# A change to a kernel

A Trainium2 kernel in raw Bass for eight cores. Each change is traced through the code before it is run; then its result is given, and at the end why.

## The inputs

From the reference program:

~~~python
kernel_name = 'mk_conv_seq_d2_conv_nhwc256_r4_4aea4e'
~~~

The reference program's inputs, by name, type and shape, before any split over the cores:

~~~text
x: float32 [32, 56, 56, 64]
L0_conv_kernel: float32 [3, 3, 64]
L1_conv_afno_w1: float32 [2, 16, 4, 32]
L1_conv_afno_b1: float32 [2, 16, 32]
L1_conv_afno_w2: float32 [2, 16, 32, 4]
L1_conv_afno_b2: float32 [2, 16, 4]
L1_conv_wq: float32 [64, 64]
L1_conv_bq: float32 [64]
L1_conv_wk: float32 [64, 64]
L1_conv_bk: float32 [64]
L1_conv_wv: float32 [64, 64]
L1_conv_bv: float32 [64]
L1_conv_lnk_g: float32 [8, 8]
L1_conv_lnk_b: float32 [8, 8]
L1_conv_lnv_g: float32 [8, 8]
L1_conv_lnv_b: float32 [8, 8]
L1_conv_wo: float32 [64, 64]
L1_conv_bo: float32 [64]
L1_conv_w_up: float32 [512, 64]
L1_conv_b_up: float32 [512]
L1_conv_w_down: float32 [64, 512]
L1_conv_b_down: float32 [64]
L1_conv_n1_g: float32 [64]
L1_conv_n1_b: float32 [64]
L1_conv_n2_g: float32 [64]
L1_conv_n2_b: float32 [64]
L1_conv_n3_g: float32 [64]
L1_conv_n3_b: float32 [64]
~~~

## The kernel

This version passes the check below. Parts that the changes do not touch are left out, as marked.

~~~python
from contextlib import ExitStack
import numpy as np
import concourse.bass as bass
import concourse.mybir as mybir
F32 = mybir.dt.float32
I32 = mybir.dt.int32
ALU = mybir.AluOpType
ACT = mybir.ActivationFunctionType
AX_X = mybir.AxisListType.X
B, H, W, C = 32, 56, 56, 64
CORES = 8
BC = B // CORES
PAIRS = BC // 2
TOK = H * W
KW = W // 2 + 1
FREQ = KW * H
NB, EXP, HEADS = 16, 8, 8
BS, DH = C // NB, C // HEADS
# ... lines 19 to 21 left out
EPS, LAM = 1e-5, 0.01
P = 128
BANK = 512
T2 = 2 * W
NT = H // 2
CH = 8 * W
NCH = TOK // CH
QUARTERS = [(0, 7), (7, 7), (14, 7), (21, 8)]
ZT_ORDER = (0, 2, 1, 3, 4, 5, 6, 7)
KW_JOBS = [j for k, n in QUARTERS for j in ((k, 4), (k + 4, n - 4))]
assert sum(n for _, n in QUARTERS) == KW
STEPS = [(n, b) for n in range(len(QUARTERS)) for b in range(2)]
# ... lines 34 to 40 stand in the diff
KV_BANKS = (7, 0, 1, 2, 3, 4, 5)
VT_DVE = (1, 3)
LN1_FROM = NCH - 2
XT_BANK = 0
DOWN_BANKS = {False: (7, 6, 7, 6, 7, 0, 1), True: (7, 6, 7, 6, 7, 6, 7)}
UP_FIRST = [1, 2, 3, 4, 5, 6, 1, 2] + [3, 4, 5, 1, 2, 3, 4, 5]
def whole_chunks(final):
    return range(2, NCH if final else LN1_FROM)
def up_banks(final):
    down, banks = DOWN_BANKS[final], list(UP_FIRST)
    for c in whole_chunks(final):
        banks += [down[c - 1]] + [1 + (6 * (c - 2) + i) % 5 for i in range(6)] + [down[c]]
    return banks if final else banks + [4, 1, 2, 3, 4, 1, 2, 3] + [4, 1, 2, 3, 4, 7, 2, 3]
UP_BANKS = {final: up_banks(final) for final in (False, True)}
# ... lines 55 to 58 left out
NEXT_BANKS = (5, 6)
# ... lines 60 to 64 left out
DW = 2 * ZW
KP = (KW + 1) // 2
HS = 64
TAPS = [(dy, dx) for dy in range(3) for dx in range(3) if (dy, dx) != (1, 1)]
def constants():
# ... lines 70 to 96 left out
    def sum_to_first(n):
        rest, first = np.eye(n), np.zeros((n, n))
# ... lines 99 to 110 left out
def laid_out(w):
# ... lines 112 to 126 left out
    for n in range(NB):
        c, blk = n // 2, n % 2
        rows = slice(n * BS, (n + 1) * BS)
        cols = slice(n * BS - (c // 2) * 16, (n + 1) * BS - (c // 2) * 16)
# ... lines 131 to 174 left out
def build(nc, x, out, groups, places):
    ctx = ExitStack()
    with ctx:
        def sb(name, shape, dt=F32):
            return ctx.enter_context(nc.sbuf_tensor(name, shape, dt))
        stored = ctx.enter_context(nc.semaphore("stored"))
        sems = []
        def sem(name):
            s = ctx.enter_context(nc.semaphore(name))
            sems.append(s)
            return s
        big = sb("big", [P, 2 * 2 * UC * CH])
        used = groups["prep"].shape[1]
        group_sb = {"first": sb("first_w", list(groups["first"].shape)),
                    "second": sb("second_w", list(groups["second"].shape)), "kept": sb("kept_w", list(groups["kept"].shape)),
                    "prep": big[:, 0:used]}
        wt = {n: group_sb[group][0:shape[0], at:at + shape[1]] for n, (group, at, shape) in places.items()}
# ... lines 192 to 194 left out
        l1_w = sb("l1_w", [P, 2 * P])
        up_w = sb("up_w", [P, FF])
        col = {n: wt["w_cols"][:, i:i + 1] for i, n in enumerate(
            ["n1_g", "n1_b", "n2_g", "n2_b", "n3_g", "n3_b", "bq", "bk", "bv", "bo", "lnv_g", "lnv_b", "b_down"])}
        kv_w = sb("kv_w", [P, 2 * P])
        wo_v, wq_g, gc = sb("wo_v", [P, P]), sb("wq_g", [P, P]), sb("gc", [P, P])
        cb0, qb = sb("cb0", [P, 1]), sb("qb", [P, 1])
# ... lines 202 to 208 stand in the diff
        c1 = sb("c1", [P, NT * P])
        flat = sb("flat", [P, H * ZW])
        zw = flat[:, :].rearrange("p (k h r) -> p k h r", h=H, r=2)
        x3 = flat[:, 0:TOK]
        tk = sb("tk", [P, 2 * KP * P])
        tk_tile = tk[:, :].rearrange("p (t c) -> p t c", c=P)
        tk_part = tk[:, :].rearrange("p (k r c) -> p k r c", k=KP, c=P)
        parts = sb("parts", [P, 4 * FREQ])
        f_sb = parts[:, 0:2 * FREQ]
        f_mov = parts[:, 2 * FREQ:4 * FREQ].rearrange("p (b f) -> p b f", f=FREQ)
        ostage = sb("ostage", [P, TOK])
        diag = ostage[:, 0:(len(TAPS) + 1) * 32]
        u_sb = sb("u_sb", [P, U_SLOTS, CH])
        big = big[:, :].rearrange("p (n u t) -> p n u t", n=2, t=CH)
        f_hid = big
# ... lines 224 to 232 left out
        spec = sx[:, :].rearrange("p (b k h) -> p b k h", b=2, h=HS)
        vw = sx[:, 0:2 * FREQ].rearrange("p (h k r) -> p h k r", h=H, r=2)
        sq = sb("sq", [P, 2, BANK])
        over = sq
        ln_sum, ln_std, ln_rstd = (sb("ln_" + n, [P, NT * 2]) for n in ("sum", "std", "rstd"))
        kv_sum, kv_std = (sb("kv_" + n, [P, 2, BANK // DH]) for n in ("sum", "std"))
        tap_p = sb("tap_p", [P, (NCH - NEXT_DVE) * CH])
        kv_rstd = sb("kv_rstd", [P, 4, BANK // DH])
        eps, gelu_ready = sb("eps", [P, 1]), sb("gelu_ready", [P, 1])
        ln_half, ln_prod = sb("ln_half", [P, NT * 2]), sb("ln_prod", [P, NT * 2])
        kv_masked, kvt = sb("kv_masked", [P, P]), sb("kvt", [P, P])
        t1 = sb("t1", [P, P])
        mix = sb("mix", [P, P])
        ps = ctx.enter_context(nc.psum_tensor("ps", [P, 8, BANK], F32))
        first_in, second_in, mid_in, top_in, low_in, prep_in, kept_in = (sem(n) for n in (
            "first_in", "second_in", "mid_in", "top_in", "low_in", "prep_in", "kept_in"))
        diag_out, conv_mm, conv_act, conv_done, eps_set, cols_out = (sem(n) for n in (
            "diag_out", "conv_mm", "conv_act", "conv_done", "eps_set", "cols_out"))
        w_mm, w_act, w_sel, w_fold_mm, fold_out = (sem(n) for n in (
            "w_mm", "w_act", "w_sel", "w_fold_mm", "fold_out"))
        ln1_mm, ln1_sq, ln1_sum, ln1_std, ln1_rstd, x_norm, dw_mm, dw_out, x_kept, w_cols_out = (sem(n) for n in (
            "ln1_mm", "ln1_sq", "ln1_sum", "ln1_std", "ln1_rstd", "x_norm", "dw_mm", "dw_out", "x_kept", "w_cols_out"))
        x_in, next_done, next_tap, next_pool = (sem(n) for n in (
# ... lines 256 to 263 stand in the diff
            "x4_mm", "ln3_sq", "ln3_sum", "ln3_out", "ut_mm", "down_mm", "res_out", "o_out"))
        kv_mm, kc_out, kv_sqd, kv_summed, kv_stdd, kv_rstdd, k_hat, kv_acc = (sem(n) for n in (
            "kv_mm", "kc_out", "kv_sqd", "kv_summed", "kv_stdd", "kv_rstdd", "k_hat", "kv_acc"))
        dc_in, zw_ready, kvt_ready, kv_chain, t1_mm, t1_out, mix_mm, mix_ready = (sem(n) for n in (
            "dc_in", "zw_ready", "kvt_ready", "kv_chain", "t1_mm", "t1_out", "mix_mm", "mix_ready"))
        m_in = [[sem(f"m_in{n}_{b}") for b in range(2)] for n in range(len(QUARTERS))]
        def bank(b, n, parts=P):
            return ps[0:parts, b, 0:n]
        def quarter(n):
            k, m = QUARTERS[n]
            return slice(k * H, (k + m) * H)
        def st_pairs(g):
            return range(2 * g, min(2 * g + 2, KP))
        def moved(b, ri, cols):
            return f_mov[ri:P:2, b, cols], f_sb[b * C:(b + 1) * C, ri * FREQ + cols.start:ri * FREQ + cols.stop]
        def frequencies(g):
            first, n = KW_JOBS[g]
            return (f_sb.rearrange("p (r k h) -> p k r h", r=2, h=H)[:, first:first + n],
# ... lines 282 to 297 left out
        def st_copy(k):
            rows, o = pair_rows(k), (k % 2) * 2 * P
# ... lines 300 to 302 left out
        def wait_shared(eng, even, odd, job):
            if job % 2 == 0:
                eng.wait_ge(even, job // 2 + 1)
            else:
                eng.wait_ge(odd, job // 2 + 1)
        def tap_area(t, row, n):
# ... lines 309 to 311 left out
            rows = xin[:, :].rearrange("p (h w) -> p h w", w=W)
# ... lines 313 to 327 left out
        def conv_tap(dve, conv, i, row, n, done):
            to, before, src = tap_regions(conv, i, row, n)
            dve.scalar_tensor_tensor(to, src, tap_weight(i, row), before, ALU.mult, ALU.add).then_inc(done, 1)
# ... lines 331 to 333 left out
        def deviations(act, first, last, done):
            at = slice(first * 8, last * 8)
            act.activation(ln_std[0:T2, at], ln_sum[0:T2, at], ACT.Sqrt, bias=eps[0:T2, :]).then_inc(done, 1)
# ... lines 337 to 342 left out
        LN1_ORDER, LN1_BANKS = (6, 0, 1, 2, 3, 4, 5), (4, 5, 6, 0, 1, 2, 3)
        PREP_BANK, FOLD_BANK = 7, 4
# ... lines 345 to 347 left out
        def first_sync(sp):
            sp.dma_start(group_sb["first"][:, :], groups["first"]).then_inc(first_in, 16)
# ... lines 350 to 355 left out
        def first_gpsimd(pool):
# ... lines 357 to 359 left out
            pool.memset(spec[:, :, :, H:HS], 0.0)
            pool.wait_ge(second_in, 16)
            pool.tensor_tensor(y_b[:, :], col["b_down"], col["n3_b"], ALU.add)
            pool.tensor_scalar(dc_b[:, :], col["n1_b"], float(np.sqrt(W)), None, ALU.mult)
            pool.tensor_scalar(dc_s[:, :], col["n1_b"], float(np.sqrt(TOK)), None, ALU.mult)
# ... lines 365 to 370 stand in the diff
        def first_tensor(pe):
            def conv_taps(which):
                for t in which:
                    for c in range(4):
                        row = 8 * (PE_BLOCK + c)
# ... lines 376 to 381 left out
                        for r in range(4):
                            lanes = slice(32 * r, 32 * r + 32)
                            to = ps[32 * c:32 * c + 32, r, 0:CH].rearrange("p (h w) -> p h w", w=W)[:, r0:r1, c0:c1]
                            mm = pe.matmul(to, diag[lanes, (t + 1) * 32:(t + 2) * 32], src[lanes],
                                           start=(t < 0), stop=(t == len(TAPS) - 1))
                if t == len(TAPS) - 1:
                    mm.then_inc(conv_mm, 1)
            def centre_tiled():
                pe.wait_ge(prep_in, 16)
                pe.wait_ge(conv_act, 4)
                for s in range(4):
                    for r in range(4):
                        for c in range(4):
                            lanes = slice(32 * c, 32 * c + 32)
                            mm = pe.matmul(ps[0:T2, c, s * P:(s + 1) * P], conv_place(r)[lanes, s * T2:(s + 1) * T2],
                                           wt["k_centre4"][lanes, r * P:(r + 1) * P], start=(r == 0), stop=(r == 3))
                            if s == r == 3:
                                mm.then_inc(ln1_mm, 1)
            def centre(i):
                pe.wait_ge(second_in, 16)
                pe.wait_ge(conv_done, len(TAPS) * (1 if LN1_ORDER[i] == 6 else 2))
                for s in range(4):
                    t = 4 * LN1_ORDER[i] + s
                    mm = pe.matmul(ps[0:T2, LN1_BANKS[i], s * P:(s + 1) * P], x1[:, t * T2:(t + 1) * T2],
                                   wt["k_centre"][:, :], start=True, stop=True)
                mm.then_inc(ln1_mm, 1)
            def rows_dft(i):
                pe.wait_ge(x_norm, i + 1)
                pe.wait_ge(x_kept, i + 1)
                for s in range(4):
                    mm = pe.matmul(ps[:, LN1_BANKS[i], s * DW:(s + 1) * DW], tk_tile[0:T2, 4 * LN1_ORDER[i] + s, :],
                                   wt["k_dft_w"][:, :], start=True, stop=True)
                mm.then_inc(dw_mm, 1)
            def weight_products():
# ... lines 416 to 421 left out
                for u in range(UC):
                    mm = pe.matmul(ps[:, PREP_BANK, 3 * P + 3 + u:3 * P + 4 + u], wt["w_up"][:, u * P:(u + 1) * P],
                                   wt["w_n3_b0"][:, :], start=True, stop=True)
                mm.then_inc(w_mm, 1)
            def folded_weights():
                pe.wait_ge(w_act, 2)
                pe.wait_ge(w_sel, 2)
                pe.wait_ge(dw_out, LN1_BANKS.index(FOLD_BANK) + 1)
# ... lines 430 to 526 left out
        def first_vector(dve):
# ... lines 528 to 539 left out
            def weight_copies():
                biases = wt["w_cols"][:, KV_BIASES:KV_BIASES + 2]
                dve.wait_ge(w_mm, 1)
                dve.tensor_tensor(kvb_col[:, :], ps[:, PREP_BANK, 3 * P:3 * P + 2], biases, ALU.add).then_inc(w_cols_out, 1)
# ... lines 544 to 555 left out
            dve.tensor_tensor(diag[:, 32:].rearrange("p (t c) -> p t c", c=32),
                              wt["k_eye32"].unsqueeze(1).broadcast_to([P, len(TAPS), 32]),
                              wt["w_conv"].unsqueeze(2).broadcast_to([P, len(TAPS), 32]), ALU.mult).then_inc(diag_out, 1)
            dve.wait_ge(low_in, 16)
            for i, (row, n) in enumerate(DVE_ROWS):
                for t in range(len(TAPS)):
# ... lines 562 to 564 left out
                    if t or i:
                        dve.wait_ge(conv_done, i * len(TAPS) + t)
# ... lines 567 to 585 left out
            dve.tensor_copy(wo_v[:, :], ps[:, FOLD_BANK, 3 * P:4 * P])
            dve.scalar_tensor_tensor(wq_g[:, :], wt["k_image_first"][:, :], qb[:, :], ps[:, PREP_BANK, 0:P], ALU.mult, ALU.add)\
               .then_inc(fold_out, 1)
        gk, bk = wt["r_lnk_g"], wt["r_lnk_b"]
        def pair_programs(pair):
# ... lines 591 to 596 stand in the diff
            st_act, st_dve, vt_act, vt_dve, v_dve, v_pool = (sem(f"{n}_{pair}") for n in (
                "st_act", "st_dve", "vt_act", "vt_dve", "v_dve", "v_pool"))
            x4_kept, ln3_guess, ln3_rstd, u_act, u_dve, up_mm, gelu_out = (sem(f"{n}_{pair}") for n in (
                "x4_kept", "ln3_guess", "ln3_rstd", "u_act", "u_dve", "up_mm", "gelu_out"))
            def last_up(held, before):
                return before - banks[:before][::-1].index(held)
            def wait_values(eng, t):
                on_dve = sum(job <= t for job in VALUES_DVE)
                if t in VALUES_DVE:
# ... lines 606 to 614 stand in the diff
                if c in RELU_DVE[step]:
                    eng.wait_ge(relu_dve, on_dve)
                else:
                    eng.wait_ge(relu_act, job + 1 - on_dve)
            def wait_u(eng, c):
                if c < U_ACT:
                    eng.wait_ge(u_act, c + 1)
                else:
                    eng.wait_ge(u_dve, c + 1 - U_ACT)
            def wait_u_slot(eng, c):
                if c >= U_SLOTS:
                    eng.wait_ge(up_mm, 2 * UC * (c - U_SLOTS + 1))
                    eng.wait_ge(res_out, groups_done + c - U_SLOTS + 1)
            def ln1_product(pe, x1_next, g):
                if g == 0:
                    pe.wait_ge(next_done, len(TAPS))
                if g < 2:
                    pe.wait_ge(o_out, groups_done + LN1_FROM - 1)
                if g == NEXT_DVE:
                    pe.wait_ge(next_pool, len(TAPS))
                if g >= 2:
                    pe.wait_ge(next_out, g - 1)
                for s in range(4):
                    t = 4 * g + s
                    mm = pe.matmul(ps[0:T2, NEXT_BANKS[g % 2], s * P:(s + 1) * P], x1_next[:, t * T2:(t + 1) * T2],
                                   wt["k_centre"][:, :], start=True, stop=True)
                mm.then_inc(next_mm, 1)
# ... lines 642 to 656 left out
            DW_BANKS = (2, 3, 4, 7, 5)
            def row_transform(pe, g):
# ... lines 659 to 661 left out
                for s in range(4):
                    mm = pe.matmul(ps[:, DW_BANKS[g % 5], s * DW:(s + 1) * DW], tk_tile[0:T2, 4 * g + s, :],
                                   wt["k_dft_w"][:, :], start=True, stop=True)
                mm.then_inc(next_dw_mm, 1)
# ... lines 666 to 670 left out
            def pair_sync(sp):
                if not final:
                    sp.wait_ge(conv_mm, 1)
                    sp.wait_ge(conv_done, len(DVE_ROWS) * len(TAPS))
                    sp.dma_start(xin[:, :], x[pair + 1, :, :]).then_inc(x_in, 16)
                for n in range(len(QUARTERS)):
                    sp.wait_ge(f_act, n + 1)
                    sp.wait_ge(f_dve, n + 1)
                    for b in range(2):
                        for ri in range(2):
                            sp.dma_start(*moved(b, ri, quarter(n))).then_inc(m_in[n][b], 16)
                for c, n in STORES:
                    at = slice(c * CH, (c + n) * CH)
                    sp.wait_ge(o_out, groups_done + c + n)
                    sp.dma_start(out[pair, :, at], ostage[:, at]).then_inc(stored, 16)
            def pair_tensor(pe):
                pe.wait_ge(spectrum_copied, NT // 4)
                for g in ZT_ORDER:
                    first, n = KW_JOBS[g]
                    if pair > 0 and g == DOWN_BANKS[False][NCH - 1]:
                        pe.wait_ge(o_out, groups_done)
                    if pair == 0 and g == FOLD_BANK:
                        pe.wait_ge(fold_out, 1)
                    for i, k in enumerate(range(first, first + n)):
                        mm = pe.transpose(ps[0:T2, g, i * P:(i + 1) * P], flat[:, k * T2:(k + 1) * T2], eye[:, :])
                    mm.then_inc(zt_mm, 1)
                if pair == 0:
                    pe.wait_ge(kept_in, 16)
                for g, (first, n) in enumerate(KW_JOBS):
                    wait_shared(pe, zt_act, zt_dve, g)
                    for i, k in enumerate(range(first, first + n)):
                        mm = pe.matmul(ps[:, g, i * T2:(i + 1) * T2], tk_tile[0:T2, k, :],
                                       wt["k_dft_h"][:, :], start=True, stop=True)
                    mm.then_inc(dh_mm, 1)
                def layer1(step, sub):
                    n, b = STEPS[step]
                    cols = QUARTERS[n][1] * H
# ... lines 708 to 744 stand in the diff
                            o, at = ((k % 2) * 2 + b) * P, (b * KW + 2 * k) * HS
# ... lines 746 to 762 stand in the diff
                    wait_shared(pe, st_act, st_dve, 2 * part + 1)
                    last = [ks[-1] for _, ks, _ in inverse_banks(part)]
                    for i in range(4):
                        for ri, name in enumerate(("k_idft_re", "k_idft_im")):
                            for odd in range(2):
                                k = 8 * part + 2 * i + odd
                                if k < KW:
                                    rows = slice(odd * HS, odd * HS + H)
                                    mm = pe.matmul(ps[:, ST_BANKS[2 * part + odd], i * T2:(i + 1) * T2],
                                                   tk_part[rows, k // 2, ri, :], wt[name][rows, :],
                                                   start=(ri == 0), stop=(ri == 1))
                                    if ri == 1 and k in last:
                                        mm.then_inc(ih_mm, 1)
                pe.wait_ge(v_out, steps_done + 8)
                def rows_back(g):
                    for s in range(4):
                        t = 4 * g + s
                        mm = pe.matmul(ps[0:DW, g, s * P:(s + 1) * P], sx[:, t * DW:(t + 1) * DW], wt["k_centre"][:, :],
                                       start=True, stop=True)
                    mm.then_inc(vt_mm, 1)
                def image_rows(g):
                    if g in VT_DVE:
                        pe.wait_ge(vt_dve, VT_DVE.index(g) + 1)
# ... lines 786 to 789 left out
                def kv(t):
# ... lines 791 to 794 left out
                    for s in range(2):
                        at = (2 * t + s) * T2
                        mm = pe.matmul(ps[0:T2, held, s * 2 * P:(s + 1) * 2 * P], x3[:, at:at + T2],
                                       kv_w[:, :], start=True, stop=True)
                    mm.then_inc(kv_mm, 1)
# ... lines 800 to 802 left out
                def kv_products(t):
# ... lines 804 to 807 left out
                    for s in range(2):
                        mm = pe.matmul(bank(6, P + 2), vhat[0:T2, t % 3, s, :], khat[0:T2, t % 3, s, :],
                                       start=(t == 0 and s == 0), stop=(t == KV_JOBS - 1 and s == 1))
                    mm.then_inc(kv_acc, 1)
                for t in range(NT // 4 + 5):
# ... lines 813 to 816 left out
                    if t >= 5:
# ... lines 818 to 820 left out
                        for s in range(4):
                            mm = pe.transpose(ps[:, g, s * T2:(s + 1) * T2], tk_tile[0:T2, 4 * g + s, :],
                                              eye[0:T2, 0:T2])
                        mm.then_inc(x3_mm, 1)
# ... lines 825 to 840 left out
                def u_transposes(c):
# ... lines 842 to 844 left out
                    for s in range(4):
                        mm = pe.transpose(ps[:, XT_BANK, s * T2:(s + 1) * T2], tk_tile[0:T2, 4 * c + s, :],
# ... lines 847 to 849 left out
                for g in range(NT // 4):
                    for s in range(4):
                        mm = pe.matmul(ps[0:T2, g, s * P:(s + 1) * P], x3[:, (4 * g + s) * T2:(4 * g + s + 1) * T2], mix[:, :],
# ... lines 853 to 855 left out
                def up(c, jobs):
                    for j in jobs:
# ... lines 858 to 868 left out
                        rows = slice(b * C, (b + 1) * C)
                        pe.matmul(bank(banks[job], CH), up_w[rows, u * P:(u + 1) * P], u_sb[rows, c % U_SLOTS, :],
                                  start=True, stop=True).then_inc(up_mm, 1)
                def down(c, u):
# ... lines 873 to 880 left out
                    for b in range(2):
                        mm = pe.matmul(ps[b * C:(b + 1) * C, down_banks[c], 0:CH],
                                       wt["w_down"][:, u * C:(u + 1) * C], m_hid[:, c % 2, 2 * u + b, :],
                                       start=(u == 0), stop=(u == UC - 1))
                    if u == UC - 1:
                        mm.then_inc(down_mm, 1)
# ... lines 887 to 916 left out
                for u in range(UC if final else UC - 1):
                    down(NCH - 1, u)
                if not final:
# ... lines 920 to 924 left out
            def pair_scalar(act):
                for g in range(0, 8, 2):
                    first, n = KW_JOBS[g]
                    act.wait_ge(zt_mm, steps_done + ZT_ORDER.index(g) + 1)
                    act.activation(tk_tile[0:T2, first:first + n, :],
                                   bank(g, n * P, T2).rearrange("p (k c) -> p k c", c=P), ACT.Copy).then_inc(zt_act, 1)
                for g in range(0, 8, 2):
                    act.wait_ge(dh_mm, steps_done + g + 1)
# ... lines 933 to 966 stand in the diff
                    act.wait_ge(vt_mm, groups_done + g + 1)
                    act.activation(tk[0:DW, g * BANK:(g + 1) * BANK], bank(g, BANK, DW), ACT.Copy).then_inc(vt_act, 1)
                rows_copy(0)
                rows_copy(2)
                def kv_square(t):
# ... lines 972 to 1029 left out
                for c in range(NCH):
# ... lines 1031 to 1034 left out
                    for j in range(2 * UC):
                        job = c * 2 * UC + j
                        act.wait_ge(up_mm, job + 1)
                        act.activation(m_hid[:, c % 2, j, :], bank(banks[job], CH), ACT.Gelu,
                                       bias=up_b[:, j // 2:j // 2 + 1]).then_inc(gelu_out, 1)
# ... lines 1040 to 1042 left out
                if not final:
# ... lines 1044 to 1047 left out
            def pair_vector(dve):
                if pair == 0:
                    dve.wait_ge(cols_out, 1)
                for g in range(1, 8, 2):
                    first, n = KW_JOBS[g]
                    dve.wait_ge(zt_mm, steps_done + ZT_ORDER.index(g) + 1)
                    dve.tensor_copy(tk_tile[0:T2, first:first + n, :],
                                    bank(g, n * P, T2).rearrange("p (k c) -> p k c", c=P)).then_inc(zt_dve, 1)
                dve.wait_ge(dh_mm, steps_done + 1)
                dve.tensor_scalar(ps[:, 0, 0:1], ps[:, 0, 0:1], dc_s[:, :], None, ALU.add).then_inc(dc_in, 1)
                for g in range(1, 8, 2):
                    dve.wait_ge(dh_mm, steps_done + g + 1)
# ... lines 1060 to 1095 stand in the diff
                for part in range(4):
                    for i, (_, ks, held) in enumerate(inverse_banks(part)):
                        at = slice(ks[0], ks[-1] + 1, 2)
                        rows = vw[:, :, at, :].rearrange("p h k r -> p k h r")
                        dve.wait_ge(ih_mm, steps_done + 2 * part + i + 1)
                        dve.tensor_tensor(rows, bank(held, len(ks) * T2).rearrange("p (k h r) -> p k h r", h=H, r=2),
                                          zw[:, at, :, :], ALU.add).then_inc(v_out, 1)
# ... lines 1103 to 1105 left out
                def kv_squares_sum(t):
# ... lines 1107 to 1109 left out
                    dve.tensor_reduce(kv_sum[0:T2, t % 2, :],
                                      kv_sq[0:T2, t % 4, :].rearrange("p (n c) -> p n c", c=DH), AX_X, ALU.add)\
# ... lines 1112 to 1124 left out
                for t in range(NT // 4 + 2):
                    if t < len(VT_DVE):
                        rows_copy(VT_DVE[t])
                    if t < NT // 4:
                        dve.wait_ge(iw_mm, groups_done + t + 1)
                        dve.tensor_tensor(bank(t, BANK, T2), bank(t, BANK, T2), c1[0:T2, t * BANK:(t + 1) * BANK],
                                          ALU.add).then_inc(x2_out, 1)
# ... lines 1132 to 1158 left out
                dve.wait_ge(kv_chain, pair + 1)
                dve.scalar_tensor_tensor(kvt[:, :], bk[:, :], ps[:, 6, P:P + 1], kv_masked[:, :],
                                         ALU.mult, ALU.add).then_inc(kvt_ready, 1)
                dve.wait_ge(t1_mm, pair + 1)
                dve.tensor_copy(t1[:, :], bank(0, P)).then_inc(t1_out, 1)
                dve.wait_ge(mix_mm, pair + 1)
                dve.tensor_tensor(mix[:, :], bank(1, P), gc[:, :], ALU.add).then_inc(mix_ready, 1)
# ... lines 1166 to 1168 left out
                def ln3_inverses(batch):
                    first, last = LN3_BATCHES[batch]
                    at = slice(first * 8, last * 8)
                    half, y, prod = (a[0:T2, at] for a in (ln_half, ln_rstd, ln_prod))
                    guesses = batch * (2 + 3 * NEWTON_STEPS - 1)
                    dve.wait_ge(ln3_sum, groups_done + last)
                    dve.tensor_scalar(half, ln_sum[0:T2, at], EPS, -0.5, ALU.add, ALU.mult).then_inc(ln3_guess, 1)
                    dve.wait_ge(ln3_guess, guesses + 1)
                    dve.tensor_scalar(y.bitcast(I32), half.bitcast(I32), -0.5, float(0x5f3759df - 0x40400000),
                                      ALU.mult, ALU.add).then_inc(ln3_guess, 1)
                    for step in range(NEWTON_STEPS):
                        done = guesses + 2 + 3 * step
                        dve.wait_ge(ln3_guess, done)
                        dve.tensor_tensor(prod, half, y, ALU.mult).then_inc(ln3_guess, 1)
# ... lines 1183 to 1200 left out
                def output(c):
# ... lines 1202 to 1204 left out
                    dve.tensor_tensor(ostage[:, at], bank(down_banks[c], CH), ostage[:, at], ALU.add).then_inc(o_out, 1)
# ... lines 1206 to 1217 left out
                for c in range(NCH):
                    if U_ACT < c + 1 < NCH and (final or c not in whole_chunks(final)):
                        u_copy(c + 1)
                    if not final:
                        for t in range(taps_done, taps_done + NEXT_TAPS[c]):
                            if t == 0:
                                dve.wait_ge(x_in, 16)
# ... lines 1225 to 1227 left out
                            if c in whole_chunks(final) and t == taps_done:
                                u_copy(c + 1)
                        taps_done += NEXT_TAPS[c]
                    if c >= 1 and (final or c < LN1_FROM):
                        output(c - 1)
                    if not final:
# ... lines 1234 to 1238 left out
                if not final:
                    dve.wait_ge(next_std, 1)
                    inverses(dve, 0, NT // 4, next_rstd)
                    dve.wait_ge(next_rstd, 1)
                    for g in range(NT // 4):
# ... lines 1244 to 1254 stand in the diff
                            pool.wait_ge(next_pool, t)
# ... lines 1256 to 1261 stand in the diff
                        .then_inc(ones_out, 1)
                for t in range(KV_JOBS):
                    pool.wait_ge(kv_rstdd, jobs_done + t + 1)
                    pool.wait_ge(kc_out, jobs_done + t + 1)
                    if t >= 3:
# ... lines 1267 to 1272 left out
                def residual(c):
                    if c == 0 and pair > 0:
                        pool.wait_ge(stored, 16 * len(STORES) * pair)
                    wait_u(pool, c)
                    pool.tensor_scalar(ostage[:, c * CH:(c + 1) * CH], u_sb[:, c % U_SLOTS, :], col["n3_g"], y_b[:, :],
                                       ALU.mult, ALU.add).then_inc(res_out, 1)
# ... lines 1279 to 1284 left out
        with nc.Block() as block:
            @block.sync
            def _(sp):
# ... lines 1288 to 1292 left out
            def _(pe):
# ... lines 1294 to 1297 left out
            def _(act):
# ... lines 1299 to 1302 left out
            def _(dve):
# ... lines 1304 to 1307 left out
            def _(pool):
# ... lines 1309 to 1327 left out
~~~

## The check

Each version is built for the chip and then run in the instruction-level simulator with its race detector on. The run must end, and the outputs must be finite and agree with the reference within bounds. A version can fail by a data race, a semaphore race, a deadlock, NaN or inf, wrong values, a read of memory that it has not written, or a refusal by the build. The simulator fills memory that was never written with NaN and refuses most reads of bytes that still belong to an earlier tile.

## Change 1, to the kernel above

~~~diff
--- before.py
+++ after.py
@@ -34,7 +34,13 @@
 HC = 2 * NB * HID // P
 ROW_TILES = P // 32
 CHUNK_OF = [2 * (j % ROW_TILES) + j // ROW_TILES for j in range(HC)]
-ST_BANKS = [(len(STEPS) * HC + g) % 6 for g in range(6)] + [6, 7]
+LAST_STEP = len(STEPS) - 1
+def l1_bank(step, j):
+    return (step + j) % 8
+def l2_bank(step):
+    return l1_bank(step + 1, 0)
+ST_BANKS = [l1_bank(LAST_STEP, j) for j in range(2, HC)] + [l2_bank(LAST_STEP - 1), l2_bank(LAST_STEP)]
+POOL_TAPS_FIRST = 5
 UC = FF // P
 KV_JOBS = NT // 2
 KV_AHEAD, KV_LAG = 6, 6
@@ -202,7 +208,7 @@
         y_b = sb("y_b", [P, 1])
         kvb_col = sb("kvb_col", [P, 2])
         up_b = sb("up_b", [P, UC])
-        shrink_lo, over_b = sb("shrink_lo", [P, 1]), sb("over_b", [P, 1])
+        shrink_lo, over_b, plus_b = (sb(n, [P, 1]) for n in ("shrink_lo", "over_b", "plus_b"))
         dc_b, dc_s = sb("dc_b", [P, 1]), sb("dc_s", [P, 1])
         xin = sb("xin", [P, TOK])
         x1 = sb("x1", [P, TOK])
@@ -256,8 +262,8 @@
             "x_in", "next_done", "next_tap", "next_pool"))
         next_mm, next_out, next_sq, next_sum, next_std, next_rstd, next_norm, next_dw_mm, next_dw_out = (sem(n) for n in (
             "next_mm", "next_out", "next_sq", "next_sum", "next_std", "next_rstd", "next_norm", "next_dw_mm", "next_dw_out"))
-        zt_mm, dh_mm, over_out, spec_out, st_mm, ih_mm, v_out = (sem(n) for n in (
-            "zt_mm", "dh_mm", "over_out", "spec_out", "st_mm", "ih_mm", "v_out"))
+        zt_mm, dh_mm, over_out, over_last, below_out, spec_out, spec_last, st_mm, ih_mm, v_out = (sem(n) for n in (
+            "zt_mm", "dh_mm", "over_out", "over_last", "below_out", "spec_out", "spec_last", "st_mm", "ih_mm", "v_out"))
         vt_mm, iw_mm, x2_out, ln2_sq, ln2_sum, ln2_std, ln2_rstd, ln2_out, x3_mm, x3_out, ones_out = (sem(n) for n in (
             "vt_mm", "iw_mm", "x2_out", "ln2_sq", "ln2_sum", "ln2_std", "ln2_rstd", "ln2_out", "x3_mm", "x3_out", "ones_out"))
         x4_mm, ln3_sq, ln3_sum, ln3_out, ut_mm, down_mm, res_out, o_out = (sem(n) for n in (
@@ -365,6 +371,7 @@
             pool.wait_ge(kept_in, 16)
             pool.tensor_scalar(shrink_lo[:, :], wt["b_l2"][:, :], -1.0, -LAM, ALU.mult, ALU.add)
             pool.tensor_scalar(over_b[:, :], wt["b_l2"][:, :], -LAM, None, ALU.add)
+            pool.tensor_scalar(plus_b[:, :], wt["b_l2"][:, :], LAM, None, ALU.add)
             for n in ("r_lnk_g", "r_lnk_b"):
                 last = pool.tensor_tensor(wt[n][:, :], wt[n][:, :], wt["k_head_mask"][:, :], ALU.mult)
             last.then_inc(cols_out, 1)
@@ -591,6 +598,7 @@
             final = pair == PAIRS - 1
             banks, down_banks = UP_BANKS[final], DOWN_BANKS[final]
             groups_done, jobs_done, steps_done = pair * (NT // 4), pair * KV_JOBS, pair * len(STEPS)
+            shrunk = pair * LAST_STEP
             spectrum_copied = next_dw_out if pair else dw_out
             zt_act, zt_dve, f_act, f_dve, relu_act, relu_dve, l1_mm, l2_mm = (sem(f"{n}_{pair}") for n in (
                 "zt_act", "zt_dve", "f_act", "f_dve", "relu_act", "relu_dve", "l1_mm", "l2_mm"))
@@ -606,9 +614,9 @@
                     eng.wait_ge(v_dve, on_dve)
                 else:
                     eng.wait_ge(v_pool, t + 1 - on_dve)
-            def wait_hid_slot(eng, step, half):
+            def wait_hid_slot(eng, step):
                 if step >= 2:
-                    eng.wait_ge(l2_mm, 2 * (step - 2) + half + 1)
+                    eng.wait_ge(l2_mm, step - 1)
             def wait_relu(eng, job):
                 step, c = divmod(job, HC)
                 on_dve = sum(len(chunks) for chunks in RELU_DVE[:step]) + sum(d <= c for d in RELU_DVE[step])
@@ -708,37 +716,40 @@
                     if sub == 0:
                         pe.wait_ge(m_in[n][b], 32 * (pair + 1))
                     for g in range(ROW_TILES):
-                        job = step * HC + sub * ROW_TILES + g
-                        if job < 6:
-                            wait_shared(pe, f_act, f_dve, job)
+                        j = sub * ROW_TILES + g
+                        if step == 0:
+                            wait_shared(pe, f_act, f_dve, j)
+                        elif j < HC - 1:
+                            wait_relu(pe, (step - 1) * HC + j + 1)
+                        elif step == 1:
+                            wait_relu(pe, 0)
                         else:
-                            wait_relu(pe, job - 6)
+                            pe.wait_ge(below_out, shrunk + step - 1)
                         rows = slice(32 * g, 32 * g + 32)
-                        pe.matmul(bank(job % 6, cols), l1_w[rows, sub * P:(sub + 1) * P], f_mov[rows, b, quarter(n)],
+                        pe.matmul(bank(l1_bank(step, j), cols), l1_w[rows, sub * P:(sub + 1) * P], f_mov[rows, b, quarter(n)],
                                   start=True, stop=True).then_inc(l1_mm, 1)
                 def layer2(step, half):
                     cols = QUARTERS[STEPS[step][0]][1] * H
-                    if half == 0 and step < 2:
-                        wait_shared(pe, f_act, f_dve, 6 + step)
-                    elif half == 0:
-                        pe.wait_ge(spec_out, steps_done + step - 1)
+                    if half == 0 and step < LAST_STEP:
+                        wait_relu(pe, (step + 1) * HC)
                     for last in (2, 3):
                         wait_relu(pe, step * HC + half * ROW_TILES + last)
                     for q in range(ROW_TILES):
                         j = half * ROW_TILES + q
                         c = CHUNK_OF[j]
-                        mm = pe.matmul(ps[32 * q:32 * q + 32, 6 + step % 2, 0:cols],
+                        mm = pe.matmul(ps[32 * q:32 * q + 32, l2_bank(step), 0:cols],
                                        wt["w_l2"][:, c * 32:(c + 1) * 32], f_hid[:, step % 2, j, 0:cols],
                                        start=(half == 0), stop=(half == 1))
-                    mm.then_inc(l2_mm, 1)
+                    if half == 1:
+                        mm.then_inc(l2_mm, 1)
                 def spectrum_transposes(g):
                     if g < 6:
-                        job = len(STEPS) * HC - 6 + g
-                        wait_relu(pe, job)
-                        last = min(max(2 * k + 1 for k in st_pairs(g)), KW - 1)
-                        pe.wait_ge(spec_out, steps_done + max(i + 1 for i, (n, _) in enumerate(STEPS) if QUARTERS[n][0] <= last))
-                    else:
-                        pe.wait_ge(spec_out, steps_done + len(STEPS))
+                        wait_relu(pe, LAST_STEP * HC + 2 + g)
+                    last = min(max(2 * k + 1 for k in st_pairs(g)), KW - 1)
+                    steps = max(i + 1 for i, (n, _) in enumerate(STEPS) if QUARTERS[n][0] <= last)
+                    pe.wait_ge(spec_out, shrunk + min(steps, LAST_STEP))
+                    if steps > LAST_STEP:
+                        pe.wait_ge(spec_last, pair + 1)
                     for k in st_pairs(g):
                         n = pair_rows(k)
                         for b in range(2):
@@ -746,17 +757,14 @@
                             mm = pe.transpose(ps[0:n, ST_BANKS[g], o:o + P], sx[:, at:at + n], eye[:, :])
                     mm.then_inc(st_mm, 1)
                 for step in range(len(STEPS)):
-                    layer1(step, 0)
+                    for sub in range(2):
+                        layer1(step, sub)
                     if step >= 1:
-                        layer2(step - 1, 1)
-                    layer1(step, 1)
-                    if step == len(STEPS) - 1:
-                        for g in range(2):
-                            spectrum_transposes(g)
-                    layer2(step, 0)
-                spectrum_transposes(2)
-                layer2(len(STEPS) - 1, 1)
-                for g in range(3, 8):
+                        for half in range(2):
+                            layer2(step - 1, half)
+                for half in range(2):
+                    layer2(LAST_STEP, half)
+                for g in range(8):
                     spectrum_transposes(g)
                 for part in range(4):
                     wait_shared(pe, st_act, st_dve, 2 * part)
@@ -933,34 +941,38 @@
                     if g == 0:
                         act.wait_ge(dc_in, pair + 1)
                     act.activation(*frequencies(g), ACT.Copy).then_inc(f_act, 1)
-                def hidden(step, half):
+                def hidden(step):
                     cols = QUARTERS[STEPS[step][0]][1] * H
-                    wait_hid_slot(act, step, half)
-                    for c in range(half * ROW_TILES, (half + 1) * ROW_TILES):
+                    wait_hid_slot(act, step)
+                    for c in range(HC):
                         if c not in RELU_DVE[step]:
                             job = step * HC + c
                             act.wait_ge(l1_mm, job + 1)
-                            act.activation(f_hid[:, step % 2, c, 0:cols], bank(job % 6, cols), ACT.Relu,
+                            act.activation(f_hid[:, step % 2, c, 0:cols], bank(l1_bank(step, c), cols), ACT.Relu,
                                            bias=wt["b_l1"][:, CHUNK_OF[c]:CHUNK_OF[c] + 1]).then_inc(relu_act, 1)
                 def above(step):
-                    cols = QUARTERS[STEPS[step][0]][1] * H
-                    act.wait_ge(l2_mm, 2 * step + 2)
-                    if step >= 2:
-                        act.wait_ge(spec_out, steps_done + step - 1)
-                    act.activation(over[:, step % 2, 0:cols], bank(6 + step % 2, cols), ACT.Relu,
-                                   bias=over_b[:, :]).then_inc(over_out, 1)
+                    n, b = STEPS[step]
+                    first, count = QUARTERS[n]
+                    act.wait_ge(l2_mm, step + 1)
+                    if step < LAST_STEP:
+                        act.activation(spec[:, b, first:first + count, 0:H],
+                                       bank(l2_bank(step), count * H).rearrange("p (k h) -> p k h", h=H),
+                                       ACT.Identity, bias=plus_b[:, :]).then_inc(below_out, 1)
+                    else:
+                        act.wait_ge(spec_out, shrunk + step - 1)
+                        act.activation(over[:, step % 2, 0:count * H], bank(l2_bank(step), count * H), ACT.Relu,
+                                       bias=over_b[:, :]).then_inc(over_last, 1)
                 def spectrum_copies(g):
                     act.wait_ge(st_mm, steps_done + g + 1)
                     for k in st_pairs(g):
                         cp = act.activation(*st_copy(k), ACT.Copy)
                     cp.then_inc(st_act, 1)
                 for step in range(len(STEPS)):
-                    hidden(step, 0)
+                    hidden(step)
                     if step >= 1:
                         above(step - 1)
-                    hidden(step, 1)
+                above(LAST_STEP)
                 spectrum_copies(0)
-                above(len(STEPS) - 1)
                 for g in range(2, 8, 2):
                     spectrum_copies(g)
                 def rows_copy(g):
@@ -1060,36 +1072,43 @@
                     dve.tensor_copy(*frequencies(g)).then_inc(f_dve, 1)
                 dve.wait_ge(zt_mm, steps_done + 1)
                 dve.tensor_scalar(zw[:, 0, :, 0], zw[:, 0, :, 0], dc_b[:, :], None, ALU.add).then_inc(zw_ready, 1)
-                def hidden(step, half):
+                def hidden(step):
                     cols = QUARTERS[STEPS[step][0]][1] * H
-                    wait_hid_slot(dve, step, half)
-                    for c in range(half * ROW_TILES, (half + 1) * ROW_TILES):
+                    wait_hid_slot(dve, step)
+                    for c in range(HC):
                         if c in RELU_DVE[step]:
                             job = step * HC + c
                             dve.wait_ge(l1_mm, job + 1)
-                            dve.tensor_scalar(f_hid[:, step % 2, c, 0:cols], bank(job % 6, cols),
+                            dve.tensor_scalar(f_hid[:, step % 2, c, 0:cols], bank(l1_bank(step, c), cols),
                                               wt["b_l1"][:, CHUNK_OF[c]:CHUNK_OF[c] + 1], 0.0, ALU.add, ALU.max)\
                                .then_inc(relu_dve, 1)
-                def shrink(step):
+                def band(step):
                     n, b = STEPS[step]
                     first, count = QUARTERS[n]
+                    dve.wait_ge(below_out, shrunk + step + 1)
+                    if step >= 2:
+                        dve.wait_ge(spec_out, shrunk + step - 1)
+                    dve.tensor_scalar(over[:, step % 2, 0:count * H].rearrange("p (k h) -> p k h", h=H),
+                                      spec[:, b, first:first + count, 0:H], 0.0, 2 * LAM, ALU.max, ALU.min).then_inc(over_out, 1)
+                def shrink_last():
+                    n, b = STEPS[LAST_STEP]
+                    first, count = QUARTERS[n]
                     src, above = (a.rearrange("p (k h) -> p k h", h=H) for a in (
-                        bank(6 + step % 2, count * H), over[:, step % 2, 0:count * H]))
-                    dve.wait_ge(over_out, steps_done + step + 1)
+                        bank(l2_bank(LAST_STEP), count * H), over[:, LAST_STEP % 2, 0:count * H]))
+                    dve.wait_ge(over_last, pair + 1)
                     dve.scalar_tensor_tensor(spec[:, b, first:first + count, 0:H], src, shrink_lo[:, :], above,
-                                             ALU.subtract, ALU.min).then_inc(spec_out, 1)
+                                             ALU.subtract, ALU.min).then_inc(spec_last, 1)
                 def spectrum_copies(g):
                     dve.wait_ge(st_mm, steps_done + g + 1)
                     for k in st_pairs(g):
                         cp = dve.tensor_copy(*st_copy(k))
                     cp.then_inc(st_dve, 1)
                 for step in range(len(STEPS)):
-                    hidden(step, 0)
-                    hidden(step, 1)
+                    hidden(step)
                     if step >= 1:
-                        shrink(step - 1)
+                        band(step - 1)
+                shrink_last()
                 spectrum_copies(1)
-                shrink(len(STEPS) - 1)
                 for g in range(3, 8, 2):
                     spectrum_copies(g)
                 dve.wait_ge(zw_ready, pair + 1)
@@ -1244,11 +1263,9 @@
                         ln1_norm(dve, g)
                 output(NCH - 1)
             def pair_gpsimd(pool):
-                if not final:
+                def next_taps(taps):
                     rows = (8 * NEXT_DVE, H - 8 * NEXT_DVE)
-                    pool.wait_ge(x_in, 16)
-                    pool.wait_ge(ln1_mm, LN1_BANKS.index(0))
-                    for t in range(len(TAPS)):
+                    for t in taps:
                         to, before, src = tap_regions(x1, t, *rows)
                         product = tap_product(t, *rows, tap_p[:, :])
                         if t:
@@ -1256,6 +1273,19 @@
                         pool.tensor_scalar(product, src, tap_weight(t, rows[0]), None, ALU.mult).then_inc(next_tap, 1)
                         pool.wait_ge(next_tap, t + 1)
                         pool.tensor_tensor(to, before, product, ALU.add).then_inc(next_pool, 1)
+                if not final:
+                    pool.wait_ge(x_in, 16)
+                    pool.wait_ge(ln1_mm, LN1_BANKS.index(0))
+                    next_taps(range(POOL_TAPS_FIRST))
+                for step in range(LAST_STEP):
+                    n, b = STEPS[step]
+                    first, count = QUARTERS[n]
+                    part = spec[:, b, first:first + count, 0:H]
+                    pool.wait_ge(over_out, shrunk + step + 1)
+                    pool.tensor_tensor(part, part, over[:, step % 2, 0:count * H].rearrange("p (k h) -> p k h", h=H), ALU.subtract)\
+                        .then_inc(spec_out, 1)
+                if not final:
+                    next_taps(range(POOL_TAPS_FIRST, len(TAPS)))
                 for t in range(NT // 4):
                     pool.wait_ge(iw_mm, groups_done + t + 1)
                     pool.memset(tk[0:T2, t * BANK:(t + 1) * BANK].rearrange("p (n c) -> p n c", c=C)[:, :, 0:1], 1.0)\
~~~

### Trace

1. The diff in order.
- Constants: `LAST_STEP`, `l1_bank`, `l2_bank`, new `ST_BANKS`, `POOL_TAPS_FIRST = 5`.
- SBUF: `plus_b` [P,1] is added and written by Pool in `first_gpsimd`.
- Semaphores: `over_last`, `below_out`, `spec_last` are new. `shrunk = pair * LAST_STEP` becomes the base of the seven-per-pair counts.
- `wait_hid_slot`: `l2_mm` now counts once per step.
- PE: layer 1 rotates over eight banks, layer 2 reuses one of them, and all transposes follow layer 2.
- ACT: `above` writes `spec` (in `sx`) for steps 0..6 and `over` for step 7.
- DVE: `band` writes `over`, and `shrink_last` handles step 7.
- Pool: taps 0..4, seven subtractions, then taps 5..7.

2. Banks. `ST_BANKS` has eight entries for g = 0..7, so `range(2, HC)` gives six and HC = 8. Step 0 uses banks 0..7, step 1 banks 1..7,0, step 4 banks 4..7,0..3, step 7 banks 7,0..6. `l2_bank` is 1, 2, ..., 7, 0 for steps 0..7. `ST_BANKS` = [1,2,3,4,5,6,7,0].

3. Can layer 1 overwrite an unread bank? At step 0, `wait_shared(pe, f_act, f_dve, j)` covers all eight dh banks. At step s, j < 7 uses bank (s+j)%8, last held by (s-1, j+1), and the wait is `(step - 1) * HC + j + 1`. For s=4, j=2 that is job 27, bank 6, equal to (3+3)%8. At j=7, s=1, bank 0 held job 0, closed by `wait_relu(pe, 0)`. At j=7, s=4, bank 3 is `l2_bank(2)`; the wait is `below_out` >= shrunk+3, so `above(2)` has read it. At s=7 bank 6 is `l2_bank(5)`, and the wait of shrunk+6 covers `above(5)`. No reader is left out.

4. Layer 2. `layer2(s-1)` writes bank s%8, which held (s,0); `wait_relu(pe, (step + 1) * HC)` names that job. Step 7 skips this and writes bank 0, held by (7,1), job 57. Is that ReLU complete? Half 0 waits on jobs 58 and 59 before reading `f_hid` chunks 0..3. Chunk 1 is the output of job 57, so the bank is released by the same completion that the chunk read needs. The contents of `RELU_DVE` are left out; this coverage of chunks 0..3 by `last in (2, 3)` is a requirement of the operand read itself. Half 0 starts and half 1 accumulates, each q in its own quadrant. The Trainium skill says different column tiles may share a bank on disjoint partitions. Layer 1's four row tiles go to four different banks, as the skill requires of row tiles.

5. Hidden slots. `mm.then_inc(l2_mm, 1)` runs only at half 1. `hidden(2)` waits for 1, after layer2(0); `hidden(5)` for 4; `hidden(7)` for 6, after layer2(5). Slot step%2 is free each time.

6. Could the wider PE order deadlock? PE issues layer1(s), then layer2(s-1). layer2(s-1) needs relu (s,0), which needs `l2_mm` >= s-1, supplied by layer2(s-2) before layer1(s). layer1(s,7) needs above(s-2), which follows ACT's hidden(s-1) and needs layer2(s-2), already issued. ACT's above(s-1) follows hidden(s), whose jobs all come from layer1(s). DVE's band(s-1) needs above(s-1) and Pool subtraction s-3. Pool needs band in order. Pool's first five taps need `x_in`, whose SP waits are on first-phase semaphores, and `ln1_mm`. No cycle closes.

7. `over` slots. band(2) waits `spec_out` >= shrunk+1: Pool has read step 0. band(6) waits 5, covering steps 0..4. ACT's above(7) writes slot 1, last read by Pool's step 5; `act.wait_ge(spec_out, shrunk + step - 1)` is 6, steps 0..5. `shrink_last` waits `over_last`. `over` aliases `sq`; later ACT use follows `st_mm`, which PE raises only after transposes behind `spec_out` and `spec_last`. At pair 1, `band(0)` follows `below_out`, downstream of PE, ACT and pair 0's spectrum work.

8. `spec` ownership. ACT writes the slice, DVE reads it after `below_out`, and Pool modifies it after `over_out`, so Pool is behind both. Slices differ per step. Can ACT overwrite `vw` of pair 0, the same `sx`? PE's `rows_back` read it after `v_out`, ACT's row copies wait on `vt_mm`, and above(0) comes after pair 1's layer 2. Closed.

9. Transposes. g=0: last frequency 3, steps 2, wait 2. g=1: 7, steps 4. g=4: 19, steps 6. g=5: 23, steps 8, so `spec_out` 7 and `spec_last` pair+1. Banks 1..6 wait on jobs 58+g, matching (7, 2+g). Bank 7 was read by above(6), which precedes subtraction 6, and `spec_out` 7 covers it. Bank 0 was read by above(7) and `shrink_last`, both before `spec_last`. Pair 1 counts are 14 and 2, equal to totals raised. The inverse products wait for both copies before reusing the pair of banks; `inverse_banks` is left out.

10. Arithmetic, y = layer output plus bias. ACT: y+λ. DVE: clamp(y+λ, 0, 2λ) = clamp(y,-λ,λ)+λ. The difference is y - clamp(y,-λ,λ), the soft shrink; with λ=0.01, y=0.03 gives 0.04-0.02=0.02, y=0 gives 0.01-0.01=0, y=-0.03 gives -0.02-0=-0.02. Step 7 gives min(y+λ, relu(y-λ)), the same function.

11. `plus_b`: does ACT see it? Pool writes it before the `last` that raises `cols_out`. DVE waits `cols_out` before its `f_dve` copies, PE's step 0 waits `f_dve`, and above(0) waits `l2_mm`. One wait chain ties ACT to the bias. `ALU.add` with None matches the form of `over_b` beside it.

12. Operand legality. Pool touches only SBUF (`spec`, `over`), as the Trainium skill requires because GpSimd has no PSUM access. ACT reads PSUM [P, count, 56] and writes SBUF with an Identity function and pointer bias. DVE's band has one SBUF input. The largest width is 8*56=448, under 512. The added `plus_b` holds 4 bytes per partition. The printed semaphore declarations total 137.

13. Pool split. Taps 5..7 begin with `pool.wait_ge(next_pool, 5)`, already reached; each product raises `next_tap` and each add waits for it. Later readers wait for eight `next_pool`.

14. Nothing in steps 2 to 13 leaves an access unordered. The riskiest new access is layer 1's j=7 write over an unread layer 2 bank, closed by `pe.wait_ge(below_out, shrunk + step - 1)`; the next is above(7)'s slot write, closed by its `spec_out` wait. The residual risk lies in omitted bodies such as `inverse_banks`. The forecast is that the version passes.

Verdict before the run: it passes the check (chance of passing: 87 in 100).

### Result

The version passed the check. It also gave the right result on a Trainium2 chip.

## Why change 1 passed

A near version failed with a semaphore race:

~~~text
SemaphoreRace: Activation (I-2514) increments semaphore 144:over_out from 7 to 8 and is not ordered after Pool (I-4359)'s wait for it >= 7, which can be met by DVE (I-3495) (incremented it to 7) and also by this update: on hardware the wait may pass after either.
~~~

From that version to this one:

~~~diff
--- before.py
+++ after.py
@@ -263,6 +263,6 @@
         next_mm, next_out, next_sq, next_sum, next_std, next_rstd, next_norm, next_dw_mm, next_dw_out = (sem(n) for n in (
             "next_mm", "next_out", "next_sq", "next_sum", "next_std", "next_rstd", "next_norm", "next_dw_mm", "next_dw_out"))
-        zt_mm, dh_mm, over_out, below_out, spec_out, spec_last, st_mm, ih_mm, v_out = (sem(n) for n in (
-            "zt_mm", "dh_mm", "over_out", "below_out", "spec_out", "spec_last", "st_mm", "ih_mm", "v_out"))
+        zt_mm, dh_mm, over_out, over_last, below_out, spec_out, spec_last, st_mm, ih_mm, v_out = (sem(n) for n in (
+            "zt_mm", "dh_mm", "over_out", "over_last", "below_out", "spec_out", "spec_last", "st_mm", "ih_mm", "v_out"))
         vt_mm, iw_mm, x2_out, ln2_sq, ln2_sum, ln2_std, ln2_rstd, ln2_out, x3_mm, x3_out, ones_out = (sem(n) for n in (
             "vt_mm", "iw_mm", "x2_out", "ln2_sq", "ln2_sum", "ln2_std", "ln2_rstd", "ln2_out", "x3_mm", "x3_out", "ones_out"))
@@ -962,5 +962,5 @@
                         act.wait_ge(spec_out, shrunk + step - 1)
                         act.activation(over[:, step % 2, 0:count * H], bank(l2_bank(step), count * H), ACT.Relu,
-                                       bias=over_b[:, :]).then_inc(over_out, 1)
+                                       bias=over_b[:, :]).then_inc(over_last, 1)
                 def spectrum_copies(g):
                     act.wait_ge(st_mm, steps_done + g + 1)
@@ -1096,5 +1096,5 @@
                     src, above = (a.rearrange("p (k h) -> p k h", h=H) for a in (
                         bank(l2_bank(LAST_STEP), count * H), over[:, LAST_STEP % 2, 0:count * H]))
-                    dve.wait_ge(over_out, steps_done + LAST_STEP + 1)
+                    dve.wait_ge(over_last, pair + 1)
                     dve.scalar_tensor_tensor(spec[:, b, first:first + count, 0:H], src, shrink_lo[:, :], above,
                                              ALU.subtract, ALU.min).then_inc(spec_last, 1)
@@ -1282,5 +1282,5 @@
                     first, count = QUARTERS[n]
                     part = spec[:, b, first:first + count, 0:H]
-                    pool.wait_ge(over_out, steps_done + step + 1)
+                    pool.wait_ge(over_out, shrunk + step + 1)
                     pool.tensor_tensor(part, part, over[:, step % 2, 0:count * H].rearrange("p (k h) -> p k h", h=H), ALU.subtract)\
                         .then_inc(spec_out, 1)
~~~

The easiest place to break was the last step. `over` is written by DVE's `band` in steps 0 to 6 and by ACT's `above` in step 7. Pool's seventh subtraction must wait for `band(6)` alone.

In the near version ACT's step 7 also did `.then_inc(over_out, 1)`. It waits for `l2_mm` >= 8, which follows the step 7 ReLUs, and for `spec_out` >= `shrunk + step - 1`, which is 6 in pair 0. The second wait puts it after Pool's subtraction 5, and neither puts it after `band(6)` or Pool's wait for 7. On DVE `band(6)` stands behind `hidden(7)`, so layer 2 of step 7 can finish without it and no wait keeps ACT from incrementing first. Pool's wait for 7 can then pass before `band(6)` has written `over` slot 0. The message says this: "Activation (I-2514) increments" to 8, unordered after Pool's wait for >= 7, which DVE or "this update" can meet.

The version that passed gives ACT `over_last`, on which `shrink_last` waits with `pair + 1`. `over_out` is then raised by DVE only, seven times per pair, so Pool's `shrunk + step + 1` names exactly one `band`. The fourth hunk rebases the wait from `steps_done` because the total per pair falls from 8 to 7. The rule behind the message: an increment that could also meet a >= wait in place of a counted one must be ordered after the wait or after the increments that the wait counted. Whether a chip would show an early pass and wrong values was not run.

The trace in hindsight. The forecast was right. The deciding fact, that `over_out` has one incrementing engine, is not stated in any step. Step 1 lists `over_last` as new and step 7 orders the data in the `over` slots, but that data order also held in the near version for ACT's write, which still raced on the count. The 137 semaphores, waits 14 and 2 for pair 1, and banks 6 and 3 in step 3 recount correctly. Step 4 rests on the unprinted `RELU_DVE` for chunks 0 and 1, step 7 on unprinted later uses of `sq`, and step 9 on the unprinted `inverse_banks`. The simulator's pass settles these doubts for the checker, and the right result on the chip was reported.

To carry over. When a change hands one step of a counted loop to another engine, check for each wait on that count whether the other engine's increment can arrive before the intended one, separately from whether its buffer accesses are ordered.
